# A change to a kernel

A Trainium2 kernel in raw Bass. Each change is traced through the code before it is run; then its result is given, and at the end why.

## The inputs

From the reference program:

~~~python
kernel_name = 'mk_adj_resnorm_d1_adj_r2_649efa'
_drawn_inputs = setup_inputs
def setup_inputs(seed: int=0):
    np.random.seed(seed)
    _w = jnp.asarray
    def _rec_inputs():
        import jax
        import jax.numpy as jnp
        _gk = jax.random.key(seed)
        x = -0.000929 + 1 * jax.random.normal(jax.random.fold_in(_gk, 1), (8192, 128), jnp.float32)
        _w = (1.0 + jnp.arange(8192, dtype=jnp.float32)) ** (-0.5)
        _w = _w / _w.mean()
        _pij = jnp.clip(0.00195312 * _w[:, None] * _w[None, :], 0.0, 1.0)
        _a = jax.random.uniform(jax.random.fold_in(_gk, 2), (8192, 8192)) < _pij
        _af = _a.astype(jnp.float32)
        adj = _af
        return (x, adj)
    x, adj = _rec_inputs()
    def _L0_gnn_setup():
        import jax, jax.numpy as jnp
        import numpy as np
        N, IN_DIM, OUT_DIM, HEADS = (2048, 128, 128, 4)
        D_K = OUT_DIM // HEADS
        NEG_SLOPE = 0.2
        key = jax.random.key(seed)
        k1, k2, k3, k4, k5 = jax.random.split(key, 5)
        H = jax.random.normal(k1, (N, IN_DIM), dtype=jnp.float32)
        A = jax.random.randint(k2, (N, N), 0, 2).astype(jnp.float32)
        W = jax.random.normal(k3, (OUT_DIM, IN_DIM), dtype=jnp.float32) * (1.0 / np.sqrt(IN_DIM))
        a_l = jax.random.normal(k4, (HEADS, D_K), dtype=jnp.float32) * 0.1
        a_r = jax.random.normal(k5, (HEADS, D_K), dtype=jnp.float32) * 0.1
        return {'H': H, 'A': A, 'W': W, 'a_l': a_l, 'a_r': a_r}
    _L0_gnn_all = _L0_gnn_setup()
    _L0_gnn_in = {k: v for k, v in _L0_gnn_all.items() if k in ('W', 'a_l', 'a_r')}
    del _L0_gnn_all
    return {'x': x, 'adj': adj, 'L0_gnn_W': _L0_gnn_in['W'], 'L0_gnn_a_l': _L0_gnn_in['a_l'], 'L0_gnn_a_r': _L0_gnn_in['a_r']}
def setup_inputs(seed=0):
    import zlib
    import numpy as np
    out = dict(_drawn_inputs(seed))
    spreads = {}
    factors = {}
    for name, (base, spread) in spreads.items():
        noise = np.random.default_rng([zlib.crc32(name.encode()), seed]).standard_normal(out[name].shape)
        drawn = base * np.exp(spread * noise) if base else spread * noise
        out[name] = jnp.asarray(drawn.astype(out[name].dtype))
    for name, factor in factors.items():
        out[name] = (out[name] * factor).astype(out[name].dtype)
    return out
~~~

## The kernel

This version passes the check below. Parts that the changes do not touch are left out, as marked.

~~~python
import numpy as np
import concourse.bass as bass
from concourse import mybir
from contextlib import ExitStack
def gat_kernel(nc, x, adj, W, a_l, a_r, out):
    fp32, bf16, fp8, i32 = mybir.dt.float32, mybir.dt.bfloat16, mybir.dt.float8e4, mybir.dt.int32
    ALU, ACT, AX = mybir.AluOpType, mybir.ActivationFunctionType, mybir.AxisListType
    P = 128
    N, D = x.shape
    H, DK = a_l.shape
    SLOPE, EPS = 0.2, 1e-5
    NT = N // P
    SUB = 8
    CI = SUB * P
    NC = N // CI
    NP = 2
    HP = H // NP
    STEPS = NT // 2
    Q = NC * NP * STEPS
    E = DK + 1
    S3 = 3 * E
    ITEMS = 2 * HP * SUB
    PB = 512 // S3
    BANKS = -(-ITEMS // PB)
    FIRST_BANKS = HP * SUB // PB
    VW = HP * 2 * S3
    WH = H * E + 2 * H
    JB = 4
# ... lines 29 to 64 stand in the diff
        def sb(name, shape, dt):
            return ctx.enter_context(nc.sbuf_tensor(name, shape, dt))
        def sem(name):
# ... lines 68 to 74 stand in the diff
        cmask = sb("cmask", [P, 2, HP, 2, CI], fp8)
        vring = sb("vring", [P, 4, 2, VW], bf16)
# ... lines 77 to 89 stand in the diff
        rden = sb("rden", [P, ITEMS // 2], fp32)
        wgt = sb("wgt", [P, ITEMS], fp32)
        st = sb("st", [P, SUB, 6], fp32)
        mv = sb("mv", [P, SUB, 2], fp32)
        epsc = sb("epsc", [P, 2 * SUB], fp32)
        vrs = sb("vrs", [P, SUB], fp32)
        rmax1 = sb("rmax1", [P, H], fp32)
        rmax = sb("rmax", [P, H], fp32)
        LATE = ITEMS * DK + 5 * SUB * D
        late = sb("late", [P, LATE], fp32)
        pm = late[:, 0:ITEMS * DK].rearrange("p (i d) -> p i d", d=DK)
        ov, mn, em, zz, xr = (late[:, ITEMS * DK + i * SUB * D:ITEMS * DK + (i + 1) * SUB * D].rearrange("p (j d) -> p j d", d=D)
                              for i in range(5))
        yout = pm.rearrange("p i d -> p (i d)").rearrange("p (j d) -> p j d", d=D)
        VF = G * 2 * H * E
# ... lines 105 to 135 stand in the diff
        dn_step, w_ready, pool_step, mn_ready, em_ready = (sem(s) for s in ("dn_step", "w_ready", "pool_step", "mn_ready", "em_ready"))
        zz_ready, z_step, mv_ready, y_ready, y_stored, xr_in = (sem(s) for s in ("zz_ready", "z_step", "mv_ready", "y_ready", "y_stored", "xr_in"))
        passed = sem("passed")
        block = ctx.enter_context(nc.Block())
        def wait(eng, s, value):
            if not (isinstance(value, int) and value <= 0):
                eng.wait_ge(s, value)
        def repeat(eng, count, body):
            body(0)
            with eng.Fori(1, count) as i:
                body(i)
        @block.sync
# ... lines 148 to 154 stand in the diff
                                 rows.rearrange("(j p) m -> p j m", p=P)).then_inc(a_loaded[n % 2], 16)
            def load_lrow(c, p):
                if c > 0:
                    sp.wait_ge(cmp_act, step_no(c - 1, p, STEPS - 1) + 1)
                    sp.wait_ge(cmp_dve, step_no(c - 1, p, STEPS - 1) + 1)
                src = l_dram[c:c + 1, p * HP * SUB:(p + 1) * HP * SUB].rearrange("o i n -> o (i n)").to_broadcast([P, HP * CI])
                sp.dma_start(lrow[:, p].rearrange("q h n -> q (h n)"), src).then_inc(lrow_in[p], 16)
            def load_v(q):
                c, p, s = WHERE[q]
                wait(sp, mm_done, q - 3)
                sp.dma_start(vring[:, q % 4], v_dram[p, :, 2 * s:2 * s + 2]).then_inc(v_in[q % 4], 16)
            def store_v(g):
# ... lines 167 to 182 stand in the diff
            for g in range(NG):
                wait(sp, x_tr, g - 3)
                sp.dma_start(xs[:, g % 4], x[g * 4 * P:(g + 1) * 4 * P, :].rearrange("(j p) d -> p j d", p=P)).then_inc(x_in[g % 4], 16)
            load_block(0)
            load_block(1)
            sp.wait_ge(l_copied, 1)
            sp.dma_start(l_dram.rearrange("(a c) i p -> (c i) a p", a=2), l_t[:, :]).then_inc(l_stored, 16)
            sp.wait_ge(l_stored, 16)
# ... lines 191 to 201 stand in the diff
            for q in range(Q):
# ... lines 203 to 209 stand in the diff
                if s == 3 and p == 1 and c < NC - 1:
                    load_lrow(c + 1, 0)
                if s == 3 and p == 0 and c > 0:
                    load_lrow(c, 1)
                if s == 16 and p == 0:
                    if c > 0:
                        store_y(c - 1)
# ... lines 217 to 228 stand in the diff
            nc.tensor.matmul(psum[:, BANKS - 2, 0:2 * H], w_nat[:, :], ablk[:, :], start=True, stop=True).then_inc(wa_done, 1)
            pe.wait_ge(wt_done, 2)
            def project(g):
                pe.wait_ge(x_copied, g + 1)
                wait(pe, wh_copied, 2 * (g - 1))
                for j in range(4):
                    last = nc.tensor.matmul(psum[:, 2 + 2 * (g % 2) + j // 2, (j % 2) * WH:(j % 2 + 1) * WH],
                                            x_t[:, g % 2, j * P:(j + 1) * P], w_t[:, :], start=(j % 2 == 0), stop=True,
                                            skip_group_check=True)
                last.then_inc(wh_done, 1)
            for g in range(NG):
                pe.wait_ge(x_in[g % 4], 16 * (g // 4 + 1))
                wait(pe, x_copied, g - 1)
                for j in range(4):
                    last = nc.tensor.transpose(psum[:, g % 2, j * P:(j + 1) * P], xs[:, g % 4, j], identf[:, :])
                last.then_inc(x_tr, 1)
                if g > 0:
                    project(g - 1)
            project(NG - 1)
            pe.wait_ge(tab_step, 1)
# ... lines 249 to 266 stand in the diff
                def opens(bank):
                    wait(pe, bank_free, BANKS * (w - 1) + bank + 1)
                    if not isinstance(c, int):
                        settle()
                def product(mask, item, i, h, b, j):
                    bank, at = item // PB, item % PB
                    opening = first and i == 0 and at == 0
                    if opening:
                        opens(bank)
                    col = (h * 2 + b) * S3
                    return nc.tensor.matmul(psum[:, bank, at * S3:(at + 1) * S3], mask[:, i, j * P:(j + 1) * P],
                                            vring[:, slot, i, col:col + S3], start=opening, stop=True, skip_group_check=True)
                pe.wait_ge(v_in[slot], 16 * ((c * NP + p) * (STEPS // 4) + 2 * u + k // 4 + 1))
                pe.wait_ge(b_ready, q + 1)
                if not isinstance(q, int):
                    settle()
                for i in range(2):
                    for h in range(HP):
# ... lines 285 to 292 stand in the diff
                for i in range(2):
                    for h in range(HP):
# ... lines 295 to 340 stand in the diff
                    nc.scalar.copy(wh[:, 4 * g + 2 * b:4 * g + 2 * b + 2, :],
                                   psum[:, 2 + 2 * (g % 2) + b, 0:2 * WH].rearrange("p (t w) -> p t w", w=WH)).then_inc(wh_copied, 1)
# ... lines 343 to 372 stand in the diff
                    act.wait_ge(lrow_in[p], 16 * (c + 1))
                wait(act, mm_done, q - 3)
                for i, h in COMPARES[:on_scalar(q)]:
                    t, hh = 2 * s + i, p * HP + h
                    last = nc.scalar.activation(bmask[:, q % 4, h, i], lrow[:, p, h], ACT.Relu,
                                                bias=rtab[:, t, H + hh:H + hh + 1], scale=BIG, saturate=False)
                last.then_inc(cmp_act, 1)
            def elu_exp(w):
                p = w % NP
# ... lines 382 to 396 stand in the diff
        @block.vector
        def _(dve):
            dve.wait_ge(consts_zero, 1)
            dve.wait_ge(a_in, 32)
            for h in range(H):
                last = nc.vector.tensor_copy(ablk[h * DK:(h + 1) * DK, h:h + H + 1:H], acol[h * DK:(h + 1) * DK, :])
            last.then_inc(ablk_done, 1)
            dve.wait_ge(consts_zero, 3)
            dve.wait_ge(w_tr, 1)
            nc.vector.tensor_copy(w_t[:, 0:H * E].rearrange("p (h e) -> p h e", e=E)[:, :, 0:DK],
# ... lines 407 to 412 stand in the diff
                nc.vector.tensor_copy(x_t[:, g % 2], psum[:, g % 2, :]).then_inc(x_copied, 1)
            dve.wait_ge(wh_copied, 2 * NG)
            l_all, r_all = wh[:, :, H * E:H * E + H], wh[:, :, H * E + H:WH]
            nc.vector.tensor_copy(lcols.rearrange("p (c h j) -> p c h j", h=H, j=SUB),
                                  l_all.rearrange("p (c j) h -> p c h j", j=SUB)).then_inc(tab_step, 1)
            nc.vector.tensor_reduce(rmax1[:, :], r_all.rearrange("p t h -> p h t"), AX.X, ALU.max).then_inc(rmax1_done, 1)
            nc.vector.memset(wh[:, :, 0:H * E].rearrange("p t (h e) -> p t h e", e=E)[:, :, :, DK], 1.0)
            nc.vector.tensor_scalar(rtab[:, :, 0:H], r_all, -1.0, None, ALU.mult)
            nc.vector.tensor_scalar(rtab[:, :, H:2 * H], r_all, BIG, None, ALU.mult).then_inc(tab_step, 1)
# ... lines 422 to 433 stand in the diff
            def weigh(g):
                wait(dve, v_rest, g - 1)
                wait(dve, v_hi, g - 1)
                w4 = wh[:, G * g:G * g + G, 0:H * E].rearrange("p t (h e) -> p t h e", e=E)
                v5 = vf[:, g % 2].rearrange("p (t h b) e -> p t h b e", h=H, b=2)
                for b in range(2):
                    vb = vv[:, G * g:G * g + G, :, b].rearrange("p t (h o) -> p t h o", o=1).to_broadcast([P, G, H, E])
# ... lines 441 to 453 stand in the diff
            for g in range(NG):
                if g + 1 < NG:
                    weigh(g + 1)
                rest(g)
# ... lines 458 to 481 stand in the diff
                    dve.wait_ge(lrow_in[p], 16 * (c + 1))
                wait(dve, mm_done, q - 3)
                for i, h in COMPARES[on_scalar(q):]:
                    t, hh = 2 * s + i, p * HP + h
                    last = nc.vector.tensor_scalar(bmask[:, q % 4, h, i], lrow[:, p, h], rtab[:, t, hh:hh + 1], None,
                                                   ALU.is_ge, saturate=False)
# ... lines 488 to 505 stand in the diff
                    n = min(PB, ITEMS - b * PB)
                    nc.vector.tensor_reduce(acc[:, b * PB:b * PB + n],
                                            psum[:, b, 0:n * S3].rearrange("p (i s e) -> p i e s", s=3, e=E),
                                            AX.X, ALU.add).then_inc(bank_free, 1)
            def take_first_sums(w):
                dve.wait_ge(half_done, STEPS * (w + 1))
                if w > 0:
                    dve.wait_ge(pool_step, POOL_STEPS * ((w - 1) // 2) + 1 + 2 * ((w - 1) % 2))
                add_parts(range(FIRST_BANKS))
            def take_last_sums(w):
                dve.wait_ge(mm_done, STEPS * (w + 1))
                add_parts(range(FIRST_BANKS, BANKS))
# ... lines 518 to 523 stand in the diff
                nc.vector.tensor_tensor(halves(dn[:, :]), acc[:, :, DK].rearrange("p (b i) -> p b i", b=2), u_c, ALU.mult).then_inc(dn_step, 1)
                dve.wait_ge(dn_step, 3 * w + 1)
                nc.vector.tensor_tensor(den[:, :], dn[:, 0:ITEMS // 2], dn[:, ITEMS // 2:ITEMS], ALU.add).then_inc(dn_step, 1)
# ... lines 527 to 529 left out
                nc.vector.tensor_tensor(halves(wgt[:, :]), u_c, rden.rearrange("p (o i) -> p o i", o=1).to_broadcast([P, 2, ITEMS // 2]),
                                        ALU.mult).then_inc(w_ready, 1)
            def add_exp(c):
                dve.wait_ge(em_ready, 2 * (c + 1))
                dve.wait_ge(zz_ready, c + 1)
                nc.vector.scalar_tensor_tensor(ov[:, :], em[:, :], -1.0, zz[:, :], ALU.add, ALU.add).then_inc(z_step, 1)
            def statistics(c):
                dve.wait_ge(z_step, 2 * c + 1)
                for j in range(SUB):
                    last = nc.vector.bn_stats(st[:, j], ov[:, j])
                last.then_inc(z_step, 1)
                dve.wait_ge(z_step, 2 * c + 2)
                for j in range(SUB):
                    last = nc.vector.bn_aggr(mv[:, j], st[:, j])
                last.then_inc(mv_ready, 1)
            add_diagonal(0, 0)
            add_diagonal(0, 1)
            compare(0)
            for q in range(Q):
                c, p, s = WHERE[q]
                w = c * NP + p
                mask_b(q)
                if q + 1 < Q:
                    compare(q + 1)
                if s == 0 and w > 0:
                    take_first_sums(w - 1)
                mask_c(q)
                if s == 0 and w > 0:
# ... lines 558 to 565 stand in the diff
                    statistics(c - 1)
            take_first_sums(NC * NP - 1)
            take_last_sums(NC * NP - 1)
            weights(NC * NP - 1)
            add_exp(NC - 1)
            statistics(NC - 1)
        @block.gpsimd
        def _(pool):
            nc.gpsimd.memset(ablk[:, :], 0.0).then_inc(consts_zero, 1)
            nc.gpsimd.memset(identf[:, :], 0.0).then_inc(consts_zero, 1)
            nc.gpsimd.memset(w_t[:, :], 0.0).then_inc(consts_zero, 1)
# ... lines 577 to 584 stand in the diff
                c, p = w // NP, w % NP
                base = POOL_STEPS * c + 2 * p
# ... lines 587 to 593 stand in the diff
                pool.wait_ge(pool_step, base + 1)
                p2 = pm.rearrange("p (b h j) d -> p b h j d", h=HP, b=2)
                nc.gpsimd.tensor_tensor(ov[:, :, mine].rearrange("p j (h d) -> p h j d", h=HP), p2[:, 0], p2[:, 1],
                                        ALU.add).then_inc(pool_step, 1)
                pool.wait_ge(pool_step, base + 2)
                nc.gpsimd.tensor_scalar(mn[:, :, mine], ov[:, :, mine], 0.0, None, ALU.min).then_inc(mn_ready, 1)
            def residual(c):
                base = POOL_STEPS * c + 4
# ... lines 602 to 608 stand in the diff
                pool.wait_ge(mv_ready, c + 1)
                nc.gpsimd.tensor_tensor(vrs[:, :], mv[:, :, 1], epsc[:, 0:SUB], ALU.add).then_inc(pool_step, 1)
                pool.wait_ge(pool_step, base + 1)
                nc.gpsimd.tensor_tensor(vrs[:, :], vrs[:, :], epsc[:, SUB:2 * SUB], ALU.pow).then_inc(pool_step, 1)
                nc.gpsimd.tensor_tensor(zz[:, :], ov[:, :], mv[:, :, 0:1].to_broadcast([P, SUB, D]),
                                        ALU.subtract).then_inc(pool_step, 1)
                pool.wait_ge(pool_step, base + 3)
                nc.gpsimd.tensor_tensor(yout[:, :], zz[:, :], vrs.rearrange("p (j o) -> p j o", o=1).to_broadcast([P, SUB, D]),
                                        ALU.mult).then_inc(pool_step, 1)
                pool.wait_ge(pool_step, base + 4)
                pool.sem_inc(y_ready, 1)
            for c in range(NC):
# ... lines 621 to 626 left out
def kernel(**inputs):
# ... lines 628 to 637 left out
    for i, (shape, dtype) in enumerate(_OUTS):
# ... lines 639 to 644 left out
~~~

## The check

Each version is built for the chip and then run in the instruction-level simulator with its race detector on. The run must end, and the outputs must be finite and agree with the reference within bounds. A version can fail by a data race, a semaphore race, a deadlock, NaN or inf, wrong values, a read of memory that it has not written, or a refusal by the build. The simulator fills memory that was never written with NaN and refuses most reads of bytes that still belong to an earlier tile. The race detector takes semaphore waits and drains, with what follows from them, as order. Queue order serves between TensorE's matmuls and transposes, except in the row-tile case below; on another engine it does not order a compute instruction's write after an earlier compute instruction's read, whatever the distance. It also counts as data races, when nothing orders them, two engines on one PSUM bank and 32-partition quadrant, reads included; two matmuls from different row tiles of one tiling mode into one bank and quadrant; and two Pool instructions in which different Q7 cores both read or both write the same 16 partitions, the cores being counted from each operand's start partition. A wait on an engine's compute instruction covers its earlier compute instructions. Most reads of SBUF or PSUM bytes last written under another tensor's name are refused, padding included.

## Change 1, to the kernel above

~~~diff
--- before.py
+++ after.py
@@ -29,36 +29,27 @@
     BLOCKS = NT // JB
     G = 4
     NG = NT // G
-    AHEAD = 16
-    HELD = 36
+    AHEAD = 8
+    LEAD = 18
+    RING = NT + 4
+    VS = 4
     BIG = 2.0 ** 100
-    ONE8 = 0x38383838
+    BYTES = (0x30, 0x38, 0x38, 0x08)
     POOL_STEPS = 9
     def step_no(c, p, s):
         return (c * NP + p) * STEPS + s
-    def tiles_at(c, p, s):
-        u, k = s // 8, s % 8
-        if p == 0 and c == 0:
-            return [AHEAD + 16 * u + 2 * k, AHEAD + 16 * u + 2 * k + 1] if u < 3 else []
-        if p == 0:
-            at = HELD + 8 * u + k
-            return [c * NT + at] if u < 3 or k < 4 else []
-        if c == NC - 1:
+    def pairs_at(q):
+        if q < 24:
+            return [AHEAD + q]
+        if q % 2 or 26 < q < STEPS:
             return []
-        base = (c + 1) * NT
-        if u < 3:
-            return [[], [0], [1], [2], [3], [4], [5], [6, 7]][k] and [base + 8 * u + i for i in [[], [0], [1], [2], [3], [4], [5], [6, 7]][k]]
-        return [base + 24 + i for i in [[0], [1, 2], [3], [4, 5], [6], [7, 8], [9], [10, 11]][k]]
+        r = (NT + q - 24) // 2 if q < STEPS else q // 2 + LEAD
+        return [r] if r < NC * STEPS else []
     WHERE = [(c, p, s) for c in range(NC) for p in range(NP) for s in range(STEPS)]
-    TURNED = [tiles_at(*w) for w in WHERE]
-    assert [n for t in TURNED for n in t] == list(range(AHEAD, NC * NT))
+    TURNED = [pairs_at(q) for q in range(Q)]
+    assert [n for t in TURNED for n in t] == list(range(AHEAD, NC * STEPS))
     def on_scalar(q):
-        beside = len(TURNED[q - 2]) if q >= 2 else 1
-        if beside == 0:
-            return 3
-        if beside == 2:
-            return 2
-        return 3 if q % 5 in (1, 3) else 2
+        return 3 if q % 6 else 2
     COMPARES = [(i, h) for i in range(2) for h in range(HP)]
     ctx = ExitStack()
     with ctx:
@@ -68,7 +59,7 @@
             return ctx.enter_context(nc.semaphore(name))
         l_dram = nc.dram_tensor("l_scratch", [NC, H * SUB, P], fp32, kind="Internal").ap()
         v_dram = nc.dram_tensor("v_scratch", [NP, P, NT, VW], bf16, kind="Internal").ap()
-        acache = sb("acache", [P, NT, CI], fp8)
+        acache = sb("acache", [P, RING, CI], fp8)
         abuf = sb("abuf", [P, 2, SUB, JB * P], fp32)
         lrow = sb("lrow", [P, NP, HP, CI], fp32)
         bmask = sb("bmask", [P, 4, HP, 2, CI], fp8)
@@ -77,13 +68,13 @@
         rtab = sb("rtab", [P, NT, 2 * H], fp32)
         uu = sb("uu", [P, NC, 2, H, SUB], fp32)
         identf = sb("identf", [P, P], fp32)
-        identb = sb("identb", [P, P], bf16)
-        diag8 = sb("diag8", [P, P], fp8)
+        pack = sb("pack", [P, P // 4], bf16)
+        diag = sb("diag", [P, P // 4], i32)
         w_nat = sb("w_nat", [P, P], fp32)
         w_t = sb("w_t", [P, WH], fp32)
         acol = sb("acol", [P, 2], fp32)
         ablk = sb("ablk", [P, 2 * H], fp32)
-        vt = sb("vt", [P, 2, G, 2 * H, S3], bf16)
+        vt = sb("vt", [P, VS, G, 2 * H, S3], bf16)
         acc = sb("acc", [P, ITEMS, E], fp32)
         dn = sb("dn", [P, ITEMS], fp32)
         den = sb("den", [P, ITEMS // 2], fp32)
@@ -105,31 +96,31 @@
         vf = late[:, 0:2 * VF].rearrange("p (s i e) -> p s i e", s=2, e=E)
         vr = late[:, 2 * VF:4 * VF].rearrange("p (s i e) -> p s i e", s=2, e=E)
         whole = acache.rearrange("p t n -> p (t n)").bitcast(fp32)
-        wh = whole[:, (NT * CI) // 4 - NT * WH:].rearrange("p (t w) -> p t w", w=WH)
-        assert AHEAD * CI <= NT * CI - 4 * NT * WH
+        wh = whole[:, (RING * CI) // 4 - NT * WH:].rearrange("p (t w) -> p t w", w=WH)
+        assert 2 * AHEAD * CI <= RING * CI - 4 * NT * WH
         brow = bmask.rearrange("p s h i n -> p (s h i n)").bitcast(fp32)
         xs = brow[:, 0:4 * 4 * P].rearrange("p (s j d) -> p s j d", s=4, d=P)
         x_t = brow[:, 16 * P:24 * P].rearrange("p (s n) -> p s n", s=2)
         crow = cmask.rearrange("p s h i n -> p (s h i n)").bitcast(fp32)
         dr = crow[:, 0:NT * H].rearrange("p (t h) -> p t h", h=H)
-        tl = crow[:, NT * H:2 * NT * H].rearrange("p (t h) -> p t h", h=H)
-        um = crow[:, 2 * NT * H:4 * NT * H].rearrange("p (b t h) -> p b t h", b=2, h=H)
+        tl = crow[:, NT * H:2 * NT * H].rearrange("p (c h j) -> p c h j", h=H, j=SUB)
+        um = crow[:, 2 * NT * H:4 * NT * H].rearrange("p (b c h j) -> p b c h j", b=2, h=H, j=SUB)
         lcols = crow[:, 4 * NT * H:5 * NT * H]
         l_t = crow[:, 5 * NT * H:6 * NT * H].rearrange("p (a n) -> p a n", n=P)
         vv = crow[:, 6 * NT * H:8 * NT * H].rearrange("p (t h b) -> p t h b", h=H, b=2)
         psum = ctx.enter_context(nc.psum_tensor("psum", [P, BANKS, 512], fp32))
-        trp = ctx.enter_context(nc.psum_tensor("trp", [P, CI], bf16))
+        trp = ctx.enter_context(nc.psum_tensor("trp", [P, 2, CI // 4], fp32))
         consts_zero, consts, w_in, a_in = sem("consts_zero"), sem("consts"), sem("w_in"), sem("a_in")
         w_tr, ablk_done, wa_done, wt_done = (sem(s) for s in ("w_tr", "ablk_done", "wa_done", "wt_done"))
         x_in = [sem(f"x_in{s}") for s in range(4)]
         x_tr, x_copied, wh_done, wh_copied = sem("x_tr"), sem("x_copied"), sem("wh_done"), sem("wh_copied")
         rmax1_done, rmax_done, tab_step, um_done = sem("rmax1_done"), sem("rmax_done"), sem("tab_step"), sem("um_done")
-        vv_done, uu_done, minus_done = sem("vv_done"), sem("uu_done"), sem("minus_done")
-        l_tr, l_copied, l_stored = sem("l_tr"), sem("l_copied"), sem("l_stored")
+        vv_done, uu_done, tl_done = sem("vv_done"), sem("uu_done"), sem("tl_done")
+        l_tr, l_copied, l_stored, l_back = sem("l_tr"), sem("l_copied"), sem("l_stored"), sem("l_back")
         v_prod, v_hi, v_rest, v_mid, v_lo = (sem(s) for s in ("v_prod", "v_hi", "v_rest", "v_mid", "v_lo"))
-        v_out = [sem("v_out0"), sem("v_out1")]
+        v_out = [sem(f"v_out{k}") for k in range(VS)]
         a_loaded = [sem("a_loaded0"), sem("a_loaded1")]
-        tr_done, evac_done, diag_made, diag_done = sem("tr_done"), sem("evac_done"), sem("diag_made"), sem("diag_done")
+        tr_done, evac_done, pack_made, diag_done = sem("tr_done"), sem("evac_done"), sem("pack_made"), sem("diag_done")
         v_in = [sem(f"v_in{k}") for k in range(4)]
         lrow_in, cmp_act, cmp_dve = [sem("lrow_in0"), sem("lrow_in1")], sem("cmp_act"), sem("cmp_dve")
         b_ready, c_ready, half_done, mm_done, bank_free = (sem(s) for s in ("b_ready", "c_ready", "half_done", "mm_done", "bank_free"))
@@ -148,7 +139,7 @@
         def _(sp):
             def load_block(n):
                 c, jb = n // BLOCKS, n % BLOCKS
-                wait(sp, tr_done, JB * (n - 1))
+                wait(sp, tr_done, JB // 2 * (n - 1))
                 for half in range(2):
                     rows = adj[c * CI + half * CI // 2:c * CI + (half + 1) * CI // 2, jb * JB * P:(jb + 1) * JB * P]
                     sp.dma_start(abuf[:, n % 2, half * SUB // 2:(half + 1) * SUB // 2],
@@ -167,16 +158,20 @@
                 sp.wait_ge(v_lo, g + 1)
                 for p in range(NP):
                     dst = v_dram[p, :, G * g:G * g + G]
-                    src = vt[:, g % 2].rearrange("q t i e -> q t (i e)")[:, :, p * VW:(p + 1) * VW]
-                    sp.dma_start(dst, src).then_inc(v_out[g % 2], 16)
+                    src = vt[:, g % VS].rearrange("q t i e -> q t (i e)")[:, :, p * VW:(p + 1) * VW]
+                    sp.dma_start(dst, src).then_inc(v_out[g % VS], 16)
+            def as_bytes(rows, c, s):
+                return rows[c * CI:(c + 1) * CI, :].rearrange("(j s w) d -> s w j d", s=4, w=P // 4)[s]
             def load_xr(c):
                 wait(sp, y_ready, c)
                 if c == 0:
                     sp.wait_ge(v_lo, NG)
-                sp.dma_start(xr[:, :], x[c * CI:(c + 1) * CI, :].rearrange("(j p) d -> p j d", p=P)).then_inc(xr_in, 16)
+                for s in range(4):
+                    sp.dma_start(xr[s::4], as_bytes(x, c, s)).then_inc(xr_in, 16)
             def store_y(c):
                 sp.wait_ge(y_ready, c + 1)
-                sp.dma_start(out[c * CI:(c + 1) * CI, :].rearrange("(j p) d -> p j d", p=P), yout[:, :]).then_inc(y_stored, 16)
+                for s in range(4):
+                    sp.dma_start(as_bytes(out, c, s), yout[s::4]).then_inc(y_stored, 16)
             sp.dma_start(w_nat[:, :], W[:, :]).then_inc(w_in, 16)
             sp.dma_start(acol[:, 0:1], a_l.rearrange("h (k o) -> (h k) o", o=1)).then_inc(a_in, 16)
             sp.dma_start(acol[:, 1:2], a_r.rearrange("h (k o) -> (h k) o", o=1)).then_inc(a_in, 16)
@@ -191,11 +186,11 @@
             load_lrow(0, 0)
             load_lrow(0, 1)
             for g in range(NG):
+                if g in (1, 4, 8, 11):
+                    load_block({1: 2, 4: 3, 8: 4, 11: 5}[g])
                 store_v(g)
-                if g in (3, 6, 9, 12):
-                    load_block(2 + (g - 3) // 3)
-            for s in range(2):
-                sp.wait_ge(v_out[s], 16 * NG)
+            for s in range(VS):
+                sp.wait_ge(v_out[s], 2 * 16 * NG // VS)
             for q in range(3):
                 load_v(q)
             loaded, turned = 6, AHEAD
@@ -203,7 +198,7 @@
                 c, p, s = WHERE[q]
                 if q + 3 < Q:
                     load_v(q + 3)
-                while loaded < NC * BLOCKS and JB * (loaded - 1) <= turned:
+                while loaded < NC * BLOCKS and JB // 2 * (loaded - 1) <= turned:
                     load_block(loaded)
                     loaded += 1
                 turned += len(TURNED[q])
@@ -217,12 +212,12 @@
                     load_xr(c)
             assert loaded == NC * BLOCKS
             store_y(NC - 1)
-            sp.wait_ge(y_stored, 16 * NC)
+            sp.wait_ge(y_stored, 4 * 16 * NC)
         @block.tensor
         def _(pe):
             def settle():
                 pe.sem_inc(passed, 1)
-            pe.wait_ge(consts, 2)
+            pe.wait_ge(consts, 1)
             pe.wait_ge(w_in, 16)
             nc.tensor.transpose(psum[:, BANKS - 1, 0:P], w_nat[:, :], identf[:, :]).then_inc(w_tr, 1)
             pe.wait_ge(ablk_done, 1)
@@ -249,18 +244,24 @@
             for a in range(2):
                 last = nc.tensor.transpose(psum[:, BANKS - 1, a * P:(a + 1) * P], lcols[:, a * P:(a + 1) * P], identf[:, :])
             last.then_inc(l_tr, 1)
-            def turn_tile(c, m, u):
-                buf, at = (m // JB) % 2, m % JB
-                if at == 0:
-                    pe.wait_ge(a_loaded[buf], 32 * (c * (BLOCKS // 2) + m // (2 * JB) + u + 1))
-                wait(pe, evac_done, c * NT + m + 8 * u)
-                if not (isinstance(c, int) and isinstance(u, int)):
+            pe.wait_ge(l_copied, 1)
+            for a in range(2):
+                last = nc.tensor.transpose(psum[:, BANKS - 2, a * P:(a + 1) * P], l_t[:, a], identf[:, :])
+            last.then_inc(l_back, 1)
+            def turn_pair(base, m, u):
+                buf = m // 2 % 2
+                if m % 2 == 0:
+                    pe.wait_ge(a_loaded[buf], 8 * base + 32 * u + 32 * (m // 4) + 32)
+                wait(pe, evac_done, base + m + 4 * u)
+                if not (isinstance(base, int) and isinstance(u, int)):
                     settle()
-                for j in range(SUB):
-                    block_hi = abuf[:, buf, j, at * P:(at + 1) * P].bitcast(bf16)[:, 1::2]
-                    last = nc.tensor.transpose(trp[:, j * P:(j + 1) * P], block_hi, identb[:, :])
+                for i in range(2):
+                    at = (2 * m + i) % JB
+                    for j in range(SUB):
+                        block_hi = abuf[:, buf, j, at * P:(at + 1) * P].bitcast(bf16)[:, 1::2]
+                        last = nc.tensor.matmul(trp[:, i, j * P // 4:(j + 1) * P // 4], block_hi, pack[:, :], start=True, stop=True)
                 last.then_inc(tr_done, 1)
-            def step(c, p, u, k, first=False, turned=()):
+            def step(c, p, u, k, first=False, turned=None):
                 slot, cslot = k % 4, k % 2
                 q = (c * NP + p) * STEPS + 8 * u + k
                 w = c * NP + p
@@ -285,8 +286,8 @@
                         for j in range(SUB):
                             last = product(bmask[:, slot, h], h * SUB + j, i, h, 0, j)
                 last.then_inc(half_done, 1)
-                for tile in turned:
-                    turn_tile(*tile)
+                if turned:
+                    turn_pair(*turned)
                 pe.wait_ge(c_ready, q + 1)
                 if not isinstance(q, int):
                     settle()
@@ -295,46 +296,40 @@
                         for j in range(SUB):
                             last = product(cmask[:, cslot, h], (HP + h) * SUB + j, i, h, 1, j)
                 last.then_inc(mm_done, 1)
-            ONE_EACH = [[k] for k in range(8)]
-            ONE_LATE = [[], [0], [1], [2], [3], [4], [5], [6, 7]]
-            TWELVE = [[0], [1, 2], [3], [4, 5], [6], [7, 8], [9], [10, 11]]
-            FOUR = [[0], [1], [2], [3], [], [], [], []]
-            def eight(c, p, u, first, of, base, tiles, moves):
+            def eight(c, p, u, first, base, pairs, moves):
                 for k in range(8):
-                    step(c, p, u, k, first=first and k == 0, turned=[(of, base + m, moves) for m in tiles[k]])
-            def first_pass(c):
-                eight(c, 0, 0, True, c, HELD, ONE_EACH, 0)
-                with pe.Fori(1, 3) as u:
-                    eight(c, 0, u, False, c, HELD, ONE_EACH, u)
-                eight(c, 0, 3, False, c, HELD + 24, FOUR, 0)
-            def second_pass(c):
-                eight(c, 1, 0, True, c + 1, 0, ONE_LATE, 0)
-                with pe.Fori(1, 3) as u:
-                    eight(c, 1, u, False, c + 1, 0, ONE_LATE, u)
-                eight(c, 1, 3, False, c + 1, 24, TWELVE, 0)
-            TWO_EACH = [[2 * k, 2 * k + 1] for k in range(8)]
-            NONE = [[]] * 8
-            pe.wait_ge(diag_made, 1)
-            for m in range(AHEAD):
-                turn_tile(0, m, 0)
+                    step(c, p, u, k, first=first and k == 0, turned=None if pairs[k] is None else (base, pairs[k], moves))
+            EVERY = list(range(8))
+            SECOND = [None if k % 2 else LEAD % 4 + k // 2 for k in range(8)]
+            NONE = [None] * 8
+            def one_pass(c, p):
+                base = c * STEPS + p * STEPS // 2 + LEAD - LEAD % 4
+                eight(c, p, 0, True, base, SECOND, 0)
+                with pe.Fori(1, 4) as u:
+                    eight(c, p, u, False, base, SECOND, u)
+            pe.wait_ge(pack_made, 1)
+            for r in range(AHEAD):
+                turn_pair(0, r, 0)
             pe.wait_ge(wh_copied, 2 * NG)
-            pe.wait_ge(l_copied, 1)
-            eight(0, 0, 0, True, 0, AHEAD, TWO_EACH, 0)
+            pe.wait_ge(tl_done, 1)
+            eight(0, 0, 0, True, AHEAD, EVERY, 0)
             with pe.Fori(1, 3) as u:
-                eight(0, 0, u, False, 0, AHEAD, TWO_EACH, 2 * u)
-            eight(0, 0, 3, False, 0, 0, NONE, 0)
-            second_pass(0)
+                eight(0, 0, u, False, AHEAD, EVERY, 2 * u)
+            eight(0, 0, 3, False, STEPS, [0, None, 1, None, None, None, None, None], 0)
+            one_pass(0, 1)
             with pe.Fori(1, NC - 1) as c:
-                first_pass(c)
-                second_pass(c)
-            first_pass(NC - 1)
-            eight(NC - 1, 1, 0, True, 0, 0, NONE, 0)
+                one_pass(c, 0)
+                one_pass(c, 1)
+            base = (NC - 1) * STEPS + LEAD - LEAD % 4
+            eight(NC - 1, 0, 0, True, base, SECOND, 0)
+            with pe.Fori(1, 3) as u:
+                eight(NC - 1, 0, u, False, base, SECOND, u)
+            eight(NC - 1, 0, 3, False, base + 12, [2, None, 3, None, None, None, None, None], 0)
+            eight(NC - 1, 1, 0, True, 0, NONE, 0)
             with pe.Fori(1, 4) as u:
-                eight(NC - 1, 1, u, False, 0, 0, NONE, 0)
+                eight(NC - 1, 1, u, False, 0, NONE, 0)
         @block.scalar
         def _(act):
-            act.wait_ge(consts, 1)
-            nc.scalar.activation(diag8[:, :], identf[:, :], ACT.Sign, scale=-1.0, saturate=False).then_inc(diag_made, 1)
             for g in range(NG):
                 act.wait_ge(wh_done, g + 1)
                 for b in range(2):
@@ -343,30 +338,28 @@
             act.wait_ge(tab_step, 3)
             for b, scale in enumerate((1.0, SLOPE)):
                 nc.scalar.activation(vv[:, :, :, b], dr[:, :, :], ACT.Exp, scale=scale).then_inc(vv_done, 1)
-            act.wait_ge(um_done, 1)
-            for b in range(2):
-                nc.scalar.activation(uu[:, :, b].rearrange("p c h j -> p c j h"),
-                                     um[:, b].rearrange("p (c j) h -> p c j h", j=SUB), ACT.Exp).then_inc(uu_done, 1)
-            def evacuate(n):
-                c, m = n // NT, n % NT
-                act.wait_ge(tr_done, n + 1)
-                if c > 0:
-                    act.wait_ge(c_ready, step_no(c - 1, 1, m // 2) + 1)
-                nc.scalar.activation(acache[:, m], trp[:, :], ACT.Sign, scale=-1.0, saturate=False).then_inc(evac_done, 1)
+            def evacuate(r):
+                act.wait_ge(tr_done, r + 1)
+                if 2 * r >= RING:
+                    before = r - RING // 2
+                    act.wait_ge(c_ready, step_no(before // STEPS, 1, before % STEPS) + 1)
+                at = 2 * r % RING
+                nc.scalar.copy(acache[:, at:at + 2].rearrange("p t n -> p (t n)").bitcast(i32),
+                               trp.rearrange("p i n -> p (i n)")).then_inc(evac_done, 1)
             def part(g, e, src, done):
-                dst = vt[:, g % 2].rearrange("p t i e -> p (t i) e")
+                dst = vt[:, g % VS].rearrange("p t i e -> p (t i) e")
                 nc.scalar.copy(dst[:, :, e:e + E], src).then_inc(done, 1)
             for g in range(NG + 1):
                 if g < NG:
                     act.wait_ge(v_prod, g + 1)
-                    if g >= 2:
-                        act.wait_ge(v_out[g % 2], 32 * (g // 2))
+                    if g >= VS:
+                        act.wait_ge(v_out[g % VS], 32 * (g // VS))
                     part(g, 0, vf[:, g % 2], v_hi)
                 if g > 0:
                     act.wait_ge(v_rest, g)
                     part(g - 1, E, vr[:, (g - 1) % 2], v_mid)
-                if g < AHEAD:
-                    evacuate(g)
+                if 2 <= g < 2 + AHEAD:
+                    evacuate(g - 2)
             def compare(q):
                 c, p, s = WHERE[q]
                 if s == 0:
@@ -382,15 +375,17 @@
                 act.wait_ge(mn_ready, w + 1)
                 nc.scalar.activation(em[:, :, p * HP * DK:(p + 1) * HP * DK], mn[:, :, p * HP * DK:(p + 1) * HP * DK],
                                      ACT.Exp).then_inc(em_ready, 1)
-            act.wait_ge(minus_done, 1)
+            act.wait_ge(um_done, 1)
+            for b in range(2):
+                nc.scalar.activation(uu[:, :, b], um[:, b], ACT.Exp).then_inc(uu_done, 1)
             compare(0)
             for q in range(Q):
                 c, p, s = WHERE[q]
+                if q + 1 < Q:
+                    compare(q + 1)
                 if q > 0:
                     for n in TURNED[q - 1]:
                         evacuate(n)
-                if q + 1 < Q:
-                    compare(q + 1)
                 if s == 6 and q > STEPS:
                     elu_exp(c * NP + p - 1)
             elu_exp(NC * NP - 1)
@@ -407,6 +402,12 @@
                                   psum[:, BANKS - 1, 0:P].rearrange("p (h d) -> p h d", d=DK)).then_inc(wt_done, 1)
             dve.wait_ge(wa_done, 1)
             nc.vector.tensor_copy(w_t[:, H * E:WH], psum[:, BANKS - 2, 0:2 * H]).then_inc(wt_done, 1)
+            dve.wait_ge(consts, 1)
+            for s, byte in enumerate(BYTES):
+                rows = slice(32 * s, 32 * s + 32)
+                nc.vector.tensor_scalar(pack[rows, :], identf[rows, rows], float(byte << 8 * s), None, ALU.mult)
+                last = nc.vector.tensor_scalar(diag[rows, :], identf[rows, rows], float(byte << 8 * s), None, ALU.mult)
+            last.then_inc(pack_made, 1)
             for g in range(NG):
                 dve.wait_ge(x_tr, g + 1)
                 wait(dve, wh_done, g - 1)
@@ -422,12 +423,9 @@
             dve.wait_ge(rmax_done, 1)
             r_top = rmax.rearrange("p (o h) -> p o h", o=1).to_broadcast([P, NT, H])
             nc.vector.tensor_tensor(dr[:, :, :], r_all, r_top, ALU.subtract).then_inc(tab_step, 1)
-            nc.vector.tensor_tensor(tl[:, :, :], l_all, r_top, ALU.add).then_inc(tab_step, 1)
             dve.wait_ge(l_tr, 1)
-            nc.vector.tensor_copy(l_t.rearrange("p a n -> p (a n)"), psum[:, BANKS - 1, 0:2 * P]).then_inc(l_copied, 1)
-            dve.wait_ge(tab_step, 4)
-            nc.vector.tensor_scalar(um[:, 0], tl[:, :, :], 1.0 - SLOPE, 0.0, ALU.mult, ALU.min)
-            nc.vector.tensor_scalar(um[:, 1], tl[:, :, :], SLOPE - 1.0, 0.0, ALU.mult, ALU.min).then_inc(um_done, 1)
+            nc.vector.tensor_copy(l_t.rearrange("p a (w s) -> p a s w", s=4),
+                                  psum[:, BANKS - 1, 0:2 * P].rearrange("p (a s w) -> p a s w", a=2, s=4)).then_inc(l_copied, 1)
             nc.vector.memset(epsc[:, 0:SUB], EPS)
             nc.vector.memset(epsc[:, SUB:2 * SUB], -0.5)
             dve.wait_ge(vv_done, 2)
@@ -441,13 +439,13 @@
                     last = nc.vector.tensor_tensor(v5[:, :, :, b], w4, vb, ALU.mult)
                 last.then_inc(v_prod, 1)
             def rest(g):
-                dst = vt[:, g % 2].rearrange("p t i e -> p (t i) e")
+                dst = vt[:, g % VS].rearrange("p t i e -> p (t i) e")
                 dve.wait_ge(v_hi, g + 1)
                 wait(dve, v_mid, g - 1)
                 wait(dve, v_lo, g - 1)
                 nc.vector.tensor_tensor(vr[:, g % 2], vf[:, g % 2], dst[:, :, 0:E], ALU.subtract).then_inc(v_rest, 1)
             def lowest(g):
-                dst = vt[:, g % 2].rearrange("p t i e -> p (t i) e")
+                dst = vt[:, g % VS].rearrange("p t i e -> p (t i) e")
                 dve.wait_ge(v_mid, g + 1)
                 nc.vector.tensor_tensor(dst[:, :, 2 * E:S3], vr[:, g % 2], dst[:, :, E:2 * E], ALU.subtract).then_inc(v_lo, 1)
             weigh(0)
@@ -458,24 +456,29 @@
                 if g > 0:
                     lowest(g - 1)
             lowest(NG - 1)
-            dve.wait_ge(uu_done, 2)
-            nc.vector.tensor_scalar(uu[:, :, 1], uu[:, :, 1], -1.0, None, ALU.mult).then_inc(minus_done, 1)
+            dve.wait_ge(l_back, 1)
+            l_rows = psum[:, BANKS - 2, 0:2 * P].rearrange("p (c h j) -> p c h j", h=H, j=SUB)
+            top = rmax.rearrange("p (o h q) -> p o h q", o=1, q=1).to_broadcast([P, NC, H, SUB])
+            nc.vector.tensor_tensor(tl, l_rows, top, ALU.add).then_inc(tl_done, 1)
+            dve.wait_ge(tl_done, 1)
+            nc.vector.tensor_scalar(um[:, 0], tl, 1.0 - SLOPE, 0.0, ALU.mult, ALU.min)
+            nc.vector.tensor_scalar(um[:, 1], tl, SLOPE - 1.0, 0.0, ALU.mult, ALU.min).then_inc(um_done, 1)
             def words(ap):
                 return ap.bitcast(i32)
-            def both_tiles(s):
-                return acache[:, 2 * s:2 * s + 2].rearrange("p t n -> p (t n)")
-            def adj_words(s):
-                return words(both_tiles(s)).rearrange("p (o n) -> p o n", o=1).to_broadcast([P, HP, 2 * CI // 4])
+            def adj_words(c, s):
+                at = (c * NT + 2 * s) % RING
+                pair = words(acache[:, at:at + 2].rearrange("p t n -> p (t n)"))
+                return pair.rearrange("p (o n) -> p o n", o=1).to_broadcast([P, HP, 2 * CI // 4])
             def mask_words(mask):
                 return words(mask.rearrange("p h i n -> p h (i n)"))
             def add_diagonal(c, half):
-                t = SUB * c + 4 * half
-                dve.wait_ge(evac_done, NT * c + t + 4)
+                n = c * NT + SUB * c + 4 * half
+                dve.wait_ge(evac_done, n // 2 + 2)
                 row = words(acache.rearrange("p t n -> p (t n)"))
-                at = (t * CI + 4 * half * P) // 4
-                diag = bass.AP(row.tensor, row.offset + at, [row.ap[0], [(CI + P) // 4, 4], [1, P // 4]])
-                ident = words(diag8).rearrange("p (o n) -> p o n", o=1).to_broadcast([P, 4, P // 4])
-                nc.vector.tensor_tensor(diag, diag, ident, ALU.bitwise_or).then_inc(diag_done, 1)
+                at = (n % RING * CI + 4 * half * P) // 4
+                loops = bass.AP(row.tensor, row.offset + at, [row.ap[0], [(CI + P) // 4, 4], [1, P // 4]])
+                nc.vector.tensor_tensor(loops, loops, diag.rearrange("p (o n) -> p o n", o=1).to_broadcast([P, 4, P // 4]),
+                                        ALU.bitwise_or).then_inc(diag_done, 1)
             def compare(q):
                 c, p, s = WHERE[q]
                 if s == 0:
@@ -488,18 +491,18 @@
                 last.then_inc(cmp_dve, 1)
             def mask_b(q):
                 c, p, s = WHERE[q]
-                dve.wait_ge(evac_done, NT * c + 2 * s + 2)
+                dve.wait_ge(evac_done, STEPS * c + s + 1)
                 dve.wait_ge(cmp_act, q + 1)
                 dve.wait_ge(cmp_dve, q + 1)
                 if s >= 4 * c or p > 0:
                     dve.wait_ge(diag_done, 2 * c + (2 if p > 0 or s >= 4 * c + 2 else 1))
                 m = mask_words(bmask[:, q % 4])
-                nc.vector.scalar_tensor_tensor(m, m, ONE8, adj_words(s), ALU.bitwise_and, ALU.bitwise_and).then_inc(b_ready, 1)
+                nc.vector.tensor_tensor(m, m, adj_words(c, s), ALU.bitwise_and).then_inc(b_ready, 1)
             def mask_c(q):
                 c, p, s = WHERE[q]
                 dve.wait_ge(b_ready, q + 1)
                 wait(dve, mm_done, q - 1)
-                nc.vector.tensor_tensor(mask_words(cmask[:, q % 2]), adj_words(s), mask_words(bmask[:, q % 4]),
+                nc.vector.tensor_tensor(mask_words(cmask[:, q % 2]), adj_words(c, s), mask_words(bmask[:, q % 4]),
                                         ALU.bitwise_xor).then_inc(c_ready, 1)
             def add_parts(banks):
                 for b in banks:
@@ -518,6 +521,8 @@
             def weights(w):
                 c, p = w // NP, w % NP
                 dve.wait_ge(bank_free, BANKS * (w + 1))
+                if w == 0:
+                    dve.wait_ge(uu_done, 2)
                 u_c = uu[:, c].rearrange("p b h j -> p b (h j)")[:, :, p * HP * SUB:(p + 1) * HP * SUB]
                 def halves(ap):
                     return ap.rearrange("p (b i) -> p b i", b=2)
@@ -558,8 +563,8 @@
                     take_last_sums(w - 1)
                 if s == 1 and w > 0:
                     weights(w - 1)
-                if c > 0 and p == 0 and s in (4 * c - 2, 4 * c):
-                    add_diagonal(c, (s - 4 * c + 2) // 2)
+                if c > 0 and p == 0 and s in (4 * c - 1, 4 * c + 1):
+                    add_diagonal(c, (s - 4 * c + 1) // 2)
                 if p == 0 and c > 0 and s == 9:
                     add_exp(c - 1)
                 if p == 0 and c > 0 and s == 10:
@@ -577,8 +582,6 @@
             pool.wait_ge(consts_zero, 2)
             nc.gpsimd.affine_select(out=identf[:, :], in_=identf[:, :], compare_op=ALU.not_equal, fill=1.0, base=0,
                                     pattern=[[-1, P]], channel_multiplier=1).then_inc(consts, 1)
-            pool.wait_ge(consts, 1)
-            nc.gpsimd.tensor_copy(identb[:, :], identf[:, :]).then_inc(consts, 1)
             pool.wait_ge(rmax1_done, 1)
             nc.gpsimd.partition_all_reduce(rmax[:, :], rmax1[:, :], P, bass.bass_isa.ReduceOp.max).then_inc(rmax_done, 1)
             def weigh_sums(w):
@@ -587,7 +590,7 @@
                 mine = slice(p * HP * DK, (p + 1) * HP * DK)
                 pool.wait_ge(w_ready, w + 1)
                 if p == 0 and c > 0:
-                    pool.wait_ge(y_stored, 16 * c)
+                    pool.wait_ge(y_stored, 4 * 16 * c)
                 nc.gpsimd.tensor_tensor(pm[:, :], acc[:, :, 0:DK],
                                         wgt.rearrange("p (i o) -> p i o", o=1).to_broadcast([P, ITEMS, DK]),
                                         ALU.mult).then_inc(pool_step, 1)
@@ -602,7 +605,7 @@
                 pool.wait_ge(mn_ready, 2 * c + 2)
                 nc.gpsimd.tensor_tensor(zz[:, :], ov[:, :], mn[:, :], ALU.subtract).then_inc(pool_step, 1)
                 pool.wait_ge(pool_step, base + 1)
-                pool.wait_ge(xr_in, 16 * (c + 1))
+                pool.wait_ge(xr_in, 4 * 16 * (c + 1))
                 nc.gpsimd.tensor_tensor(zz[:, :], zz[:, :], xr[:, :], ALU.add).then_inc(zz_ready, 1)
             def normalise(c):
                 base = POOL_STEPS * c + 5
~~~

### Trace

1. The hunks in order.
 - Constants: `AHEAD = 8` pairs, `LEAD = 18`, `RING = NT + 4`, `VS = 4`, `BYTES`, `pairs_at`, new `on_scalar`.
 - Buffers: `acache` has 68 tiles; `identb`/`diag8` become `pack`/`diag`; `vt` has 4 slots.
 - Views and semaphores: `wh` moves; `tl`/`um` go to (c h j); `trp` is fp32 [P,2,256]; `tl_done`, `l_back`, `pack_made` and two more `v_out` are added.
 - SP: block waits count pairs; `xr` and `yout` move in four DMAs at partition step 4.
 - PE: `l_back` transposes, `turn_pair` matmuls, new loop tables.
 - ACT: `evacuate` copies to int32 in a ring; `uu` exps come later; compare precedes evacuate.
 - DVE: builds `pack`/`diag`, permutes `l_t`, makes `tl`/`um` late, masks by plain AND, moves the diagonal times.
 - Pool: drops the `identb` copy; waits scale by 4.

2. Space, since `vt` grows by 12672 B. N=8192, NT=64, NC=8, E=33, S3=99, VW=396, WH=140. Bytes: acache 69632, abuf 32768, lrow 16384, bmask 16384, cmask 8192, vring 6336 give 149696. rtab 2048, uu 2048, identf 512, pack 64, diag 128, w_nat 512, w_t 560, acol 8, ablk 32 give 155608. vt 25344, acc 4224 give 185176. dn, den, rden, wgt 384; st, mv, epsc, vrs, rmax1, rmax 384; late 24576 give 210520. The Trainium skill's SBUF page leaves about 208 KiB. The slack is about 2,300 B, and rounding the few small buffers up to 32 B costs about 100. It fits. PSUM is 7 banks plus one 2048 B `trp`.

3. Is the packed word exact? `pack[32s+w, w] = byte << 8s`, so a matmul sums 0x30, 0x3800, 0x380000 and 0x08000000. Each is exact in bf16. The full sum 0x08383830 spans bits 27 to 4, which is 24 bits, exact in fp32 and in the int32 copy. `block_hi` is the high half of fp32 0 or 1. Output is fp32 in PSUM, and every matmul is its own closed group, so later `start=True` clears bits only, not data (the Trainium skill, PSUM page).

4. Do the masks survive? Compare bytes are 0x38 from `is_ge`, or Relu times 2^100, overflowing to an encoding whose 0x38 bits were already sufficient for the old AND with `ONE8`. AND with 0x30, 0x38 or 0x08 returns the adjacency byte. XOR then leaves it where the comparison is false, positive now, so the removed negation of `uu` matches the removed Sign(-1). Values are 0.5, 1, 1, 2^-6, all normal fp8. The factor depends only on the output row, so it divides out of acc over den. The lines between `den` and `wgt` are left out; the printed lines show only the ratio.

5. Is the permutation consistent? Byte 4w+s holds row 32s+w. `l_t` is written as "(w s)" from "(a s w)", so `lrow` matches. `l_back` transposes `l_t`, giving permuted rows on partitions and columns (c h j) for `uu`. `as_bytes(...)[s]` gives row 128j+32s+w to partition 4w+s through `xr[s::4]`, and `yout[s::4]` reverses it. The step of four sits in dim 0 of a DMA, where the DMA page takes the partition from. `diag[32s+w, w]` carries byte s, the self loop of partition 32s+w. All agree.

6. Do PE pairs match `pairs_at`? q=0: base 8, m 0. q=16: 8+0+4·4=24, also AHEAD+16. q=24, 26: 32, 33. q=32: base 32, m 2, 34 = 16+18. q=64: 48+2=50. q=448: 240+2=242. q=472, 474: 252+2, 252+3 = 254, 255. The assert list is 8..255. `a_loaded` at r=254: 2016+0+32=2048, and block 127 is the 64th in its buffer at 32 each. All bases are multiples of 4.

7. Can the prologue lock? SP at g=1 waits `tr_done` 2, needing evac(0) at ACT g=2; for g<4 ACT needs no `v_out`. At g=4 it waits 4: evac(2) at ACT g=4 needs `v_out[0]`≥32, from store 0. At g=8, 6: evac(4) at ACT g=6 needs store 2. At g=11, 8: evac(6) at ACT g=8 needs store 4. All those stores are already issued. The final `v_out` is 2·16·16/4 = 128, four stores of 32. Main loop: block 6 waits 10 at q=2, after pairs 8 and 9 in steps 0 and 1, and is used at q=4.

8. Is a ring tile overwritten early? r=34 lands on pair 0 and waits `c_ready` 33, the last read at q=32. Middle: r=50 lands on 16, waiting for q=48, turned at 64. Last: r=255 replaces 221, waiting `c_ready` 446, turned at 474. Is it late for use? From pair 34 on, pair 32c+s is needed at 64c+s and turned at 64c+2s-36; at s=31 that is +26 before +31. ACT's compare(q+2), ahead of evac at ACT q+1, needs only `mm_done` q-1; PE's next `turn_pair` then waits for that evac. No cycle.

9. Does the diagonal wrap or come late? n=72c+4half is a multiple of 4, as is 68, so four tiles never wrap. c=7, half 1: pair 255 is turned at 474; the OR is issued at s=29, q=477, before mask_b of s=30. Half 0 at s=27 precedes s=28. `diag` itself: `pack_made` leads through PE, ACT and `evac_done` to the OR.

10. Do aliases race? `wh` starts at byte 33792; the first 16 tiles end at 16384. Pairs from 8 on follow PE's `tl_done`, which DVE raises after every `weigh`. `um` and `tl` lie in cmask slot 0; mask_c(0) follows `cmp_act` 1, which covers the earlier ACT exps, themselves behind `um_done`. `lcols`, `l_t` and `vv` lie in slot 1: `l_tr`, `l_back`, `l_stored` through `lrow_in`, and `v_hi` order them. Bank 5: `l_back` writes after `l_copied`, behind `wh_copied` 32; DVE's read ends at `tl_done`, before PE's first product. `uu` is guarded by `uu_done` 2 at w=0. `identf` for `pack` is behind `consts` 1.

11. Are output semaphores sound? `xr_in` 64(c+1) and `y_stored` 64c demand all four DMAs of every chunk so far. Store c comes after Pool's wait, through `y_ready`. `vt` reuse at g=4 waits 32·1, the stores of g=0; DVE's low part follows `v_hi`.

12. No fault found. The riskiest new access is the ring overwrite in `evacuate`, closed by `act.wait_ge(c_ready, step_no(before // STEPS, 1, before % STEPS) + 1)`. Remaining doubt lies in the about 2,300 B of space and the left-out reciprocal lines. The forecast is a pass.

Verdict before the run: it passes the check (chance of passing: 85 in 100).

### Result

The version passed the check. It also gave the right result on a Trainium2 chip.

## Why change 1 passed

A near version failed with a data race:

~~~text
PsumBankConflict: PSUM bank conflict (core 0): Activation READ(trp) and the earlier PE WRITE(trp) both use PSUM bank 7, partitions 0-31, and nothing orders them: the earlier instruction is PE instruction #150 and engine Activation is only synchronized with PE instructions through #142.
Prior Instruction I-1884 :  PE Matmult out=[dt.float32@trp_set+480:[[512, 128], [1, 32]]] in=[dt.bfloat16@pack_set:[[32, 128], [1, 32]], dt.bfloat16@abuf_set+7425:[[16384, 128], [2, 128]]] start_tensor_calc=True stop_tensor_calc=True tile_size=(128, 128) tile_position=(0, 0)  update:S[tr_done]++1
[cut]
~~~

From that version to this one (the hunks that bear on the fault; 11 others are left out):

~~~diff
--- before.py
+++ after.py
@@ -248,18 +249,18 @@
                 last = nc.tensor.transpose(psum[:, BANKS - 2, a * P:(a + 1) * P], l_t[:, a], identf[:, :])
             last.then_inc(l_back, 1)
-            def turn_tile(base, m, u):
-                buf, at = (m // JB) % 2, m % JB
-                static = isinstance(base, int) and isinstance(u, int)
-                if at == 0:
-                    block = (base + 8 * u + m) // JB if static else None
-                    pe.wait_ge(a_loaded[buf], 32 * (block // 2 + 1) if static else 4 * base + 32 * u + 32 * (m // (2 * JB) + 1))
-                wait(pe, evac_done, base + m + 8 * u - 1)
-                if not static:
+            def turn_pair(base, m, u):
+                buf = m // 2 % 2
+                if m % 2 == 0:
+                    pe.wait_ge(a_loaded[buf], 8 * base + 32 * u + 32 * (m // 4) + 32)
+                wait(pe, evac_done, base + m + 4 * u)
+                if not (isinstance(base, int) and isinstance(u, int)):
                     settle()
-                for j in range(SUB):
-                    block_hi = abuf[:, buf, j, at * P:(at + 1) * P].bitcast(bf16)[:, 1::2]
-                    last = nc.tensor.matmul(trp[:, m % 2, j * P // 4:(j + 1) * P // 4], block_hi, pack[:, :], start=True, stop=True)
+                for i in range(2):
+                    at = (2 * m + i) % JB
+                    for j in range(SUB):
+                        block_hi = abuf[:, buf, j, at * P:(at + 1) * P].bitcast(bf16)[:, 1::2]
+                        last = nc.tensor.matmul(trp[:, i, j * P // 4:(j + 1) * P // 4], block_hi, pack[:, :], start=True, stop=True)
                 last.then_inc(tr_done, 1)
-            def step(c, p, u, k, first=False, turned=()):
+            def step(c, p, u, k, first=False, turned=None):
                 slot, cslot = k % 4, k % 2
                 q = (c * NP + p) * STEPS + 8 * u + k
@@ -340,10 +339,12 @@
             for b, scale in enumerate((1.0, SLOPE)):
                 nc.scalar.activation(vv[:, :, :, b], dr[:, :, :], ACT.Exp, scale=scale).then_inc(vv_done, 1)
-            def evacuate(n):
-                act.wait_ge(tr_done, n + 1)
-                if n >= RING:
-                    c, m = (n - RING) // NT, (n - RING) % NT
-                    act.wait_ge(c_ready, step_no(c, 1, m // 2) + 1)
-                nc.scalar.copy(acache[:, n % RING].bitcast(i32), trp[:, n % 2]).then_inc(evac_done, 1)
+            def evacuate(r):
+                act.wait_ge(tr_done, r + 1)
+                if 2 * r >= RING:
+                    before = r - RING // 2
+                    act.wait_ge(c_ready, step_no(before // STEPS, 1, before % STEPS) + 1)
+                at = 2 * r % RING
+                nc.scalar.copy(acache[:, at:at + 2].rearrange("p t n -> p (t n)").bitcast(i32),
+                               trp.rearrange("p i n -> p (i n)")).then_inc(evac_done, 1)
             def part(g, e, src, done):
                 dst = vt[:, g % VS].rearrange("p t i e -> p (t i) e")
~~~

The easiest place to break is the single PSUM bank of `trp`. TensorE now writes both halves of it for pair r, and ScalarE reads both in one copy. `wait(pe, evac_done, base + m + 4 * u)` evaluates to r, so every earlier pair is evacuated before pair r is written. `act.wait_ge(tr_done, r + 1)` orders the copy after the last of its 16 matmuls. The two engines therefore alternate on the bank.

The near version alternated halves by tile and waited one less: `wait(pe, evac_done, base + m + 8 * u - 1)`. TensorE could fill `trp[:, 1]` while ScalarE copied `trp[:, 0]`. Both halves lie in bank 7, so disjoint columns do not help. The message names that pair. Offset `trp_set+480` is half 1, j=7, and `abuf_set+7425` is buffer 0, j=7, at=1, which is tile 1. ScalarE had synchronised only through #142, and the tile-1 write is #150, which is exactly one tile of eight matmuls later.

The deciding rule is in the Trainium skill's PSUM page and in the message: two engines on one bank and quadrant must be ordered, whatever the address. The page measured such pairs raising `PSUM_COLLISION` on trn2. The near version has no chip run shown.

The trace in hindsight. The forecast was right. No step's conclusion is false, and the byte totals, pair numbers and wait counts in steps 2 to 11 recount correctly. One clause of step 8 is too narrow: it says that ScalarE's compare needs only `mm_done`, but at s = 0 `compare` also waits for `lrow_in[p]`. After the first chunk SP issues that load at s = 3 of the pass before, so no cycle follows.

The trace never closed the risk that the near version exposes. Step 2 sets down one 2048 B `trp` bank and step 8 says PE "then waits for that evac", but only against a cycle. No step tests whether ScalarE's read and TensorE's next write can share the bank. Step 12 instead ranks the ring overwrite as the riskiest access.

Step 4 rested on the left-out reciprocal lines and on the passing use of the overflowed Relu encoding. The result settles both in outcome, together with the space margin of about 2,300 B.

To carry over. When a change alters how a PSUM buffer is split or double-buffered between TensorE and an evacuating engine, compute the wait for each write and check it per bank and quadrant. Two halves within one bank and quadrant cannot be written and read at once.
